# A change to a kernel

A Trainium2 kernel in raw Bass. Each change is traced through the code before it is run; then its result is given, and at the end why.

## The inputs

From the reference program:

~~~python
kernel_name = 'mk_gnn_preln_d2_gnn_r8_d3d61d'
~~~

The reference program's inputs, by name, type and shape:

~~~text
x: float32 [1250, 1024]
src: int32 [20000]
dst: int32 [20000]
edge_weight: float32 [20000]
L0_gnn_wenc: float32 [500, 1024]
L0_gnn_benc: float32 [500]
L0_gnn_wdec: float32 [1024, 500]
L0_gnn_bdec: float32 [1024]
L0_gnn_conv_weight: float32 [500, 500]
L0_gnn_lin_weight: float32 [500, 500]
L1_gnn_W: float32 [1024, 1024]
L1_gnn_b: float32 [1024]
~~~

## The kernel

This version passes the check below. Parts that the changes do not touch are left out, as marked.

~~~python
from contextlib import ExitStack
import concourse.bass as bass
from concourse import mybir
ALU = mybir.AluOpType
ACT = mybir.ActivationFunctionType
AX = mybir.AxisListType.X
F32 = mybir.dt.float32
F32R = mybir.dt.float32r
F16 = mybir.dt.float16
BF16 = mybir.dt.bfloat16
I32 = mybir.dt.int32
U32 = mybir.dt.uint32
NODES, D, F, EDGES = 1250, 1024, 500, 20000
P = 125
T = NODES // P
KD = D // 128
KF = F // P
W = 25
NW = NODES // W
WC = W * T
WT = P // W
B = 2 * P
NB = NODES // B
BW = B // W
ALIGN = 32
SLOTS = 4
ROW = SLOTS * 128
CH = EDGES // P
RING = 8
UNITS = 13
STG = 4
XBANKS = 6
AFTER = 3
LATE = 1
ZRING = 9
HSCALE = 1024.0
MAGIC = 12582912.0
EPS = 1e-5
KEY, SLO, WHI, WLO = range(4)
def schedule():
    def norms(b):
        return [("stats", 2 * b), ("stats", 2 * b + 1), ("norm", 2 * b), ("norm", 2 * b + 1)]
    steps = norms(0) + [("edges",), ("hot", 0), ("hot", 1)]
# ... lines 44 to 53 left out
    cost = {"stats": 1.2, "norm": 0.4, "cut": 0.6, "t": 0.8, "e": 2.5, "g": 3.0, "load": 0.0}
# ... lines 55 to 64 left out
    for i in range(AFTER):
        steps += [("cut", "wl", k) for k in range(KF) if k % AFTER == i]
# ... lines 67 to 77 left out
    for t in range(T):
        steps += [("p", t), ("stats1", t)]
        counts = [("counts", t + 1)] + [("c", t + 1, q) for q in range(3)] if t + 1 < T - LATE else []
        steps += counts[:2] + [("norm1", t)] + counts[2:]
        steps += [("h1lo", t)]
    steps += [("load", "w1")]
    for t in range(T - LATE, T):
        steps += [("counts", t)] + [("c", t, q) for q in range(3)]
# ... lines 86 to 97 left out
def build(nc, x, rows_src, rows_dst, rows_w, nat_src, nat_dst, nat_w,
          wenc, benc, wdec, bdec, wconv, wlin, w1, b1, out):
    adj = nc.dram_tensor("adj_scratch", (P, NW, 2 * WC), F32).ap()
    x1d = nc.dram_tensor("x1_scratch", (NODES, D), F32).ap()
    x_t = x.rearrange("(t p) d -> p t d", p=P)
    x1_t = x1d.rearrange("(t p) d -> p t d", p=P)
    out_t = out.rearrange("(t p) d -> p t d", p=P)
    STEPS = schedule()
    banks_of = {}
    accs, his, n_bank = {}, {}, 0
    for s in STEPS:
        if s[0] in "tegspczo" or s[0] in ("bias",):
            names = {"s": [(*s, f) for f in range(KF)] if s[0] == "s" else None,
                     "p": [(*s, i) for i in range(2)], "o": [(*s, i) for i in range(2)]}.get(s[0]) or [s]
            for g in names:
                accs[g] = len(accs)
                banks_of[g] = accs[g] % XBANKS
                if s[0] in "tegscz":
                    his[g] = len(his)
    cuts = {s: i for i, s in enumerate([s for s in STEPS if s[0] == "cut"])}
    with ExitStack() as ctx:
        base = (nc.sbuf_base + 31) // 32 * 32
        def at(name, shape, dt, off):
            assert base + off <= nc.sbuf_usable_end
            return nc.alloc_sbuf_tensor_at(name, shape, dt, offset=base + off)
        def sem(name):
            return ctx.enter_context(nc.semaphore(name))
        top = [0]
        def small(name, shape, dt):
            n = 1
            for s in shape[1:]:
                n *= s
            off = top[0]
            top[0] += (n * (2 if dt in (F16, BF16) else 4) + 31) // 32 * 32
            return at(name, shape, dt, off)
        ident = small("ident", [128, 128], F32)
        lane = small("lane", [128, 128], F32)
        pcol = small("pcol", [128, 1], F32)
        ones = small("ones", [128, 2], F32)
        bd_bc = small("bd_bc", [P, D], F32)
        b1_bc = small("b1_bc", [P, D], F32)
        benc_c = small("benc_c", [P, KF], F32)
        stats = small("stats", [P, 2, 2, 6], F32)
        mv = small("mv", [P, T, 2], F32)
        std = small("std", [P, T], F32)
        rstd = small("rstd", [P, T], F32)
        nbias = small("nbias", [P, T], F32)
# ... lines 145 to 155 left out
        iota128 = small("iota128", [128, 128], F16)
        iota250 = small("iota250", [128, WC], F16)
        wbase = small("wbase", [NW, 1], F32)
        cols = small("cols", [128, 4, SLOTS, NW], F32)
# ... lines 160 to 164 left out
        CST = 20480
        assert top[0] <= CST, top[0]
        R1, R2, R3, R4, R5, R6, R7 = CST, 61440, 93440, 125440, 165440, 181440, 201920
        KEEP = 209920
        h0 = at("h0", [P, T, D], F32, R1)
        we = [at(f"we{i}", [128, KD, F], F32R, R2 + 16000 * i) for i in range(2)]
        h0T = [[at(f"h0T{b}{i}", [128, KD, B], F32R, R3 + 16000 * b + 8000 * i) for i in range(2)] for b in range(2)]
        hT = [at(f"hT{i}", [P, KF, NODES], F32R, R4 + 20000 * i) for i in range(2)]
        wc = [at(f"wc{i}", [P, KF, F], F32R, R5 + 8000 * i) for i in range(2)]
        sig = at("sig", [P, 2, B], F32, KEEP)
# ... lines 175 to 177 left out
        nat_i = at("nat_i", [P, CH], I32, R4 + 2048 * 11)
        nat_f = [at(f"nat_f{i}", [P, CH], F32, R4 + 2048 * 11 + 640 * (1 + i)) for i in range(4)]
        nat_a = at("nat_a", [P, CH, NW // 10], BF16, R4 + 2048 * 11 + 3200)
        nat_b = at("nat_b", [P, CH, 10], BF16, R4 + 2048 * 11 + 4800)
        below_i = at("below_i", [NW // 10, 10, NW], F32, R4 + 2048 * 11 + 8000)
        below = at("below", [NW // 10, 10, NW], F32, R4 + 2048 * 11 + 10016)
        hist = at("hist", [NW // 10, 10], F32, R4 + 2048 * 11 + 12032)
        o_key = at("o_key", [128, RING, WC], F32R, R6)
        o_src = [at(f"o_src{i}", [128, RING, 128], F32R, R6 + RING * WC * 4 + RING * 512 * i) for i in range(3)]
# ... lines 187 to 190 left out
        wl = [at(f"wl{i}", [P, KF, F], F32R, R2 + 8000 * i) for i in range(2)]
        st = [at("st_hi", [P, KF, NODES], F32R, R2 + 16000), at("st_lo", [P, KF, NODES], F32R, R5)]
        oU = R2 + 16000 + 20000
# ... lines 194 to 196 left out
        x1 = at("x1", [P, 2, D], F32, R1 + 25024)
        craw = [at("craw0", [P, WT, W, T], F32, R5 + 20000 + 20480), at("craw1", [P, WT, W, T], F32, R1 + 25024 + 8192)]
        wd = [at("wd_hi", [P, KF, D], F32R, oU), at("wd_lo", [P, KF, D], F32R, R1 + 40320)]
        hr = at("hr", [P, D], F32, oU + 16384)
        h1 = [at("h1_hi", [P, T, D], F16, R5 - 25024 - 20480), at("h1_lo", [P, T, D], F16, R5 + 20000)]
        oW = R1 + 25024
# ... lines 203 to 206 left out
        cut_of = {
            "we": (at("we_raw", [128, KD, F], F32, R2 + 16000), we),
            "wc": (at("wc_raw", [P, KF, F], F32, R5 + 8000), wc),
            "wl": (at("wl_raw", [P, KF, F], F32, R2 + 8000), wl),
            "wd": (at("wd_raw", [P, KF, D], F32, R1 + 40320), wd),
            "w1": (at("w1_raw", [128, KD, D], F32, oW + 32768), w1s),
        }
        assert oW + 65536 + 8192 <= R5 - 25024 - 20480 and R1 + 25024 + 8192 + 5024 <= R1 + 40320
        bank = [ctx.enter_context(nc.psum_tensor(f"bank{i}", [128, 512], F32)) for i in range(8)]
        wbank = bank[XBANKS:]
        GEN_STEPS = 7
        nat_in = sem("nat_in")
# ... lines 219 to 221 left out
        cut_in = {n: sem(f"{n}_in") for n in ("we", "wc", "wl", "wd", "w1_first", "w1_second")}
        raw_in = [sem(f"raw_in{i}") for i in range(2)]
        craw_in = [sem(f"craw_in{i}") for i in range(2)]
        xb_in = [sem(f"xb_in{i}") for i in range(2)]
        xo_in = [sem(f"xo_in{i}") for i in range(2)]
        stage_out = [sem(f"stage_out{i}") for i in range(STG)]
        x1_out = [sem(f"x1_out{i}") for i in range(2)]
# ... lines 229 to 231 left out
        onehots_nat = sem("onehots_nat")
        hist_ready = sem("hist_ready")
        hist_copied = sem("hist_copied")
# ... lines 235 to 238 left out
        cols_ready = sem("cols_ready")
        cap_acc = sem("cap_acc")
        missed_ready = sem("missed_ready")
        src_ready = sem("src_ready")
# ... lines 243 to 250 left out
        hi_ready = sem("hi_ready")
        bank_free = sem("bank_free")
        cut_hi = sem("cut_hi")
        cut_ready = sem("cut_ready")
# ... lines 255 to 259 left out
        relu_ready = sem("relu_ready")
# ... lines 261 to 263 left out
        xb_ready = sem("xb_ready")
        h1_ready = sem("h1_ready")
# ... lines 266 to 280 left out
        def acc_done(eng, g):
            eng.wait_ge(acc_ready, accs[g] + 1)
        def hi_done(eng, g):
            eng.wait_ge(hi_ready, his[g] + 1)
        def read_done(eng, g):
            eng.wait_ge(bank_free, accs[g] + 1)
        def cut_done(eng, name, k):
            eng.wait_ge(cut_ready, cuts["cut", name, k] + 1)
        def loaded(eng, name, k):
            if name == "w1":
                name = "w1_first" if k < KD // 2 else "w1_second"
            eng.wait_ge(cut_in[name], 16)
        def z_free(eng, b, k):
            i = b * KD + k - ZRING
            if i >= 0:
                acc_done(eng, ("o", 2 * (i // KD) + 1, 1))
        def unit_free(eng, u):
            n, k = divmod(u, T)
            if k == T - 1:
                acc_done(eng, ("s", n, KF - 1))
            else:
                eng.wait_ge(unit_used, n * (T - 1) + k + 1)
        @block.sync
        def _(sp):
            sp.dma_start(nat_i[:], nat_dst).then_inc(nat_in, 16)
            for t in range(T):
                sp.dma_start(h0[:, t, :], x_t[:, t, :]).then_inc(x_in[t], 16)
                if t == 3:
                    sp.dma_start(cut_of["we"][0][:], wenc.rearrange("(k p) f -> p k f", p=128)).then_inc(cut_in["we"], 16)
            sp.dma_start(benc_c[:], benc).then_inc(small_in, 16)
            sp.dma_start(bd_bc[:], bdec.broadcast_to([P, D])).then_inc(small_in, 16)
            sp.dma_start(b1_bc[:], b1.broadcast_to([P, D])).then_inc(small_in, 16)
            sp.dma_start(cut_of["wc"][0][:], wconv.rearrange("(k p) f -> p k f", p=P)).then_inc(cut_in["wc"], 16)
            def load_raw(n):
                if n >= 2:
                    sp.wait_ge(unit_ready, T * (n - 1))
                sp.dma_start(raw[:, n % 2, :, :, :].rearrange("p w d s -> p w (d s)"),
                             adj[:, BW * n:BW * (n + 1), WC:2 * WC]).then_inc(raw_in[n % 2], 16)
            def load_x(t):
                if t >= 2:
                    sp.wait_ge(x1_out[t % 2], 16 * (t // 2))
                    sp.wait_ge(relu_ready, T + t - 1)
                sp.dma_start(x1[:, t % 2, :], x_t[:, t, :]).then_inc(xb_in[t % 2], 16)
            def load_counts(k):
                if k >= 2:
                    acc_done(sp, ("c", k - 2, 2))
                sp.dma_start(craw[k % 2][:].rearrange("p w d s -> p w (d s)"),
                             adj[:, WT * k:WT * (k + 1), 0:WC]).then_inc(craw_in[k % 2], 16)
            for s in STEPS:
                if s[0] == "win":
# ... lines 331 to 360 left out
                elif s[0] == "s" and s[1] == NB - 1:
                    sp.wait_ge(unit_used, (NB - 1) * (T - 1) + 1)
                    sp.dma_start(cut_of["wd"][0][:], wdec.rearrange("(k p) f -> p k f", p=P)).then_inc(cut_in["wd"], 16)
                    load_counts(0)
                    acc_done(sp, ("s", NB - 1, KF - 1))
# ... lines 366 to 368 left out
                elif s[0] == "norm1":
                    t = s[1]
                    read_done(sp, ("p", t, 1))
                    sp.dma_start(x1_t[:, t, :], x1[:, t % 2, :]).then_inc(x1_out[t % 2], 16)
                    if t + 2 < T:
                        load_x(t + 2)
                elif s[0] == "c" and s[2] == 2 and s[1] + 2 < T:
                    load_counts(s[1] + 2)
                elif s[0] == "o":
                    t = s[1]
                    if t == 0:
                        for i in range(2):
                            sp.wait_ge(x1_out[i], 16 * (T // 2))
                        sp.wait_ge(h1_ready, T)
                    if t >= 2:
                        sp.wait_ge(out_done[t % 2], 16 * (t // 2))
                    sp.dma_start(xo[:, t % 2, :], x1_t[:, t, :]).then_inc(xo_in[t % 2], 16)
                    if t >= 1:
                        read_done(sp, ("o", t - 1, 1))
# ... lines 388 to 393 left out
        def _(pool):
            def iota(o, pattern, first, step):
                nc.gpsimd.iota(o, pattern, base=first, channel_multiplier=step,
                               allow_small_or_imprecise_dtypes=True).then_inc(iotas, 1)
            iota(lane[:], [[1, 128]], 0, 0)
            iota(pcol[:], [[0, 1]], 0, 1)
            iota(below_i[:], [[-1, 10], [1, NW]], 0, -10)
            iota(wbase[:], [[0, 1]], 0, -10 * W)
            iota(iota128[:], [[1, 128]], 0, 0)
            iota(iota250[:], [[1, WC]], 0, 0)
            nc.gpsimd.memset(epsc[:], EPS).then_inc(iotas, 1)
            nc.gpsimd.memset(ones[:], 1.0).then_inc(iotas, 1)
            nc.gpsimd.memset(dacc[:], 0.0).then_inc(iotas, 1)
            pool.wait_ge(starts_ready, 1)
            for o, a in ((ei[0], rows_src), (ei[1], rows_dst), (er[0], rows_w)):
                nc.gpsimd.indirect_dma_start(o[:], None, a, bass.IndirectOffsetOnAxis(ap=start[:], axis=0)).then_inc(rows_in, 16)
            pool.wait_ge(iotas, 9)
            for s in STEPS:
                if s[0] == "win":
                    w = s[1]
                    pool.wait_ge(stage_ready, w + 1)
                    if w:
                        pool.wait_ge(deg_sum, w)
                    nc.gpsimd.tensor_tensor(dacc[:], dacc[:], stage[:, w % STG, 0:WC], ALU.add).then_inc(deg_sum, 1)
                elif s[0] == "general":
                    pool.wait_ge(missed_ready, 1)
                    m = pool.value_load(missed[0:1, 0:1], min_val=0, max_val=1)
                    with pool.If(m != 0):
                        pool.wait_ge(deg_sum, NW)
                        nc.gpsimd.memset(dacc[:], 0.0).then_inc(gen_deg, 1)
                        with pool.Fori(0, NW) as w:
                            pool.wait_ge(gen_deg, w + 1)
                            pool.wait_ge(gen_stage, w + 1)
                            nc.gpsimd.tensor_tensor(dacc[:], dacc[:], stage[:, 0, 0:WC], ALU.add).then_inc(gen_deg, 1)
                        pool.wait_ge(gen_deg, NW + 1)
                    pool.wait_ge(deg_sum, NW)
                    nc.gpsimd.tensor_copy(ones[:, 1:2], ones[:, 0:1]).then_inc(deg_ready, 1)
                elif s[0] == "p":
                    t = s[1]
                    pool.wait_ge(small_in, 48)
                    pool.wait_ge(xb_in[t % 2], 16 * (t // 2 + 1))
                    nc.gpsimd.tensor_tensor(x1[:, t % 2, :], x1[:, t % 2, :], bd_bc[:], ALU.add).then_inc(xb_ready, 1)
                elif s[0] == "counts":
                    k = s[1]
                    pool.wait_ge(craw_in[k % 2], 16 * (k // 2 + 1))
                    diag = craw[k % 2][:, :, :, k].rearrange("p w d -> p (w d)")
                    nc.gpsimd.tensor_tensor(diag, diag, ident[0:P, 0:P], ALU.add).then_inc(diag_ready, 1)
                elif s[0] == "o":
                    t = s[1]
                    pool.wait_ge(xo_in[t % 2], 16 * (t // 2 + 1))
                    pool.wait_ge(bt_ready, t + 1)
                    nc.gpsimd.tensor_tensor(xo[:, t % 2, :], xo[:, t % 2, :], bt[:], ALU.add).then_inc(xo_ready, 1)
        @block.scalar
        def _(act):
            for s in STEPS:
# ... lines 449 to 461 left out
                elif s[0] == "cut":
                    raw_w, parts = cut_of[s[1]]
                    loaded(act, s[1], s[2])
                    if s[1:] == ("w1", 0):
                        acc_done(act, ("c", T - 1, 2))
                        for i in range(2):
                            act.wait_ge(x1_out[i], 16 * (T // 2))
                        act.wait_ge(h1_ready, T)
                    if s[1:] == ("wd", 0):
                        acc_done(act, ("s", NB - 1, KF - 1))
                    nc.scalar.copy(parts[0][:, s[2], :], raw_w[:, s[2], :]).then_inc(cut_hi, 1)
                elif s[0] == "t":
                    b, q = s[1:]
# ... lines 475 to 477 left out
                    nc.scalar.copy(h0T[b % 2][0][:, 2 * q:2 * q + 2, :],
                                   bank[banks_of[s]][:, 0:2 * B].rearrange("p (k n) -> p k n", k=2)).then_inc(hi_ready, 1)
                elif s[0] == "e":
                    b, f = s[1:]
# ... lines 482 to 484 left out
                    if (b, f) == (0, 0):
                        act.wait_ge(cols_ready, 1)
# ... lines 487 to 489 left out
                    nc.scalar.activation(sig[:, i, :], ps, ACT.Sigmoid, bias=benc_c[:, f:f + 1])
                    nc.scalar.activation(hT[0][:, f, B * b:B * (b + 1)], ps, ACT.Sigmoid,
                                         bias=benc_c[:, f:f + 1]).then_inc(hi_ready, 1)
                elif s[0] == "g":
                    t = s[1]
                    acc_done(act, s)
                    if t == 0:
                        acc_done(act, ("t", NB - 1, KD // 2 - 1))
                    nc.scalar.copy(g_[0][:, t, :], bank[banks_of[s]][0:P, 0:F]).then_inc(hi_ready, 1)
                elif s[0] == "hot":
                    w = s[1]
# ... lines 501 to 539 left out
                elif s[0] == "s":
                    n = s[1]
                    for f in range(KF):
                        g = ("s", n, f)
                        acc_done(act, g)
                        nc.scalar.copy(st[0][:, f, B * n:B * (n + 1)], bank[banks_of[g]][0:P, 0:B]).then_inc(hi_ready, 1)
                elif s[0] == "norm1":
                    t = s[1]
                    act.wait_ge(rstd_ready, T + t + 1)
                    if t >= 1:
                        act.wait_ge(h1_ready, t)
                    nc.scalar.activation(hr[:], x1[:, t % 2, :], ACT.Relu, bias=nbias[:, t:t + 1],
                                         scale=rstd[:, t:t + 1])
                    nc.scalar.activation(h1[0][:, t, :], x1[:, t % 2, :], ACT.Relu, bias=nbias[:, t:t + 1],
                                         scale=rstd[:, t:t + 1]).then_inc(relu_ready, 1)
                elif s[0] == "c":
                    k, q = s[1:]
# ... lines 557 to 571 left out
        def _(dve):
            chain = [0]
            v = nc.vector
            def link(ins):
                chain[0] += 1
                ins.then_inc(vec, 1)
                dve.wait_ge(vec, chain[0])
            def divide(o, tmp, a, n):
                link(v.tensor_scalar(tmp, a, 1.0 / n, -(n - 1) / (2.0 * n), ALU.mult, ALU.add))
                link(v.tensor_scalar(o, tmp, MAGIC, MAGIC, ALU.add, ALU.subtract))
            def statistics(t, src):
                for i in range(2):
                    ins = v.bn_stats(stats[:, t % 2, i, :], src[:, 512 * i:512 * (i + 1)])
                link(ins)
                v.bn_aggr(mv[:, t, :], stats[:, t % 2, :, :].rearrange("p a b -> p (a b)")).then_inc(mv_ready, 1)
            def norm(t, scaled):
                dve.wait_ge(mv_ready, T * scaled + t + 1)
                dve.wait_ge(std_ready, T * scaled + t + 1)
                r, m = rstd[:, t:t + 1], nbias[:, t:t + 1]
                link(v.reciprocal(r, std[:, t:t + 1]))
                if scaled:
                    link(v.tensor_tensor(r, r, dis_s[:, t:t + 1], ALU.mult))
                v.scalar_tensor_tensor(m, mv[:, t, 0:1], -1.0, r, ALU.mult, ALU.mult).then_inc(rstd_ready, 1)
            dve.wait_ge(iotas, 9)
            link(v.tensor_scalar(ident[:], lane[:], pcol[:], None, ALU.is_equal))
            link(v.tensor_scalar(below[:], below_i[:], 0.0, None, ALU.is_gt))
            dve.wait_ge(nat_in, 16)
            link(v.tensor_copy(nat_f[0][:], nat_i[:]))
            divide(nat_f[1][:], nat_f[2][:], nat_f[0][:], W)
            divide(nat_f[3][:], nat_f[2][:], nat_f[1][:], 10)
            link(v.scalar_tensor_tensor(nat_f[2][:], nat_f[3][:], -10.0, nat_f[1][:], ALU.mult, ALU.add))
            v.tensor_tensor(nat_a[:], nat_f[3][:].unsqueeze(2).broadcast_to([P, CH, NW // 10]),
                            lane[0:P, 0:NW // 10].unsqueeze(1).broadcast_to([P, CH, NW // 10]), ALU.is_equal)
            v.tensor_tensor(nat_b[:], nat_f[2][:].unsqueeze(2).broadcast_to([P, CH, 10]),
                            lane[0:P, 0:10].unsqueeze(1).broadcast_to([P, CH, 10]), ALU.is_equal).then_inc(onehots_nat, 1)
            dve.wait_ge(hist_ready, 1)
            v.tensor_copy(hist[:], bank[0][0:NW // 10, 0:10]).then_inc(hist_copied, 1)
            dve.wait_ge(starts_acc, 1)
            link(v.tensor_scalar(start_f[:], bank[1][0:NW, 0:1], 1.0 / ALIGN, -(ALIGN - 1) / (2.0 * ALIGN), ALU.mult, ALU.add))
            link(v.tensor_scalar(start_f[:], start_f[:], MAGIC, MAGIC, ALU.add, ALU.subtract))
            v.tensor_copy(start[:], start_f[:]).then_inc(starts_ready, 1)
            for s in STEPS:
# ... lines 614 to 618 left out
                elif s[0] == "cut":
                    raw_w, parts = cut_of[s[1]]
                    dve.wait_ge(cut_hi, cuts[s] + 1)
                    v.tensor_tensor(parts[1][:, s[2], :], raw_w[:, s[2], :], parts[0][:, s[2], :].bitcast(F32),
                                    ALU.subtract).then_inc(cut_ready, 1)
# ... lines 624 to 648 left out
                elif s[0] == "hot":
                    w = s[1]
                    for j in range(SLOTS):
                        p = w * SLOTS + j
                        r = p % RING
                        if p >= RING:
                            dve.wait_ge(pair_used, p - RING + 1)
                        slo = cols[:, SLO, j, w:w + 1]
                        v.tensor_scalar(o_src[0][:, r, :], iota128[:], slo, None, ALU.is_equal).then_inc(src_ready, 1)
                        if j % 2 == 0:
                            v.tensor_scalar(o_src[1][:, r, :], iota128[:], slo, cols[:, WHI, j, w:w + 1], ALU.is_equal, ALU.mult)
                        v.tensor_scalar(o_key[:, r, :], iota250[:], cols[:, KEY, j, w:w + 1], None,
                                        ALU.is_equal).then_inc(pair_ready, 1)
                elif s[0] == "t":
                    b, q = s[1:]
                    hi_done(dve, s)
                    v.tensor_tensor(h0T[b % 2][1][:, 2 * q:2 * q + 2, :],
                                    bank[banks_of[s]][:, 0:2 * B].rearrange("p (k n) -> p k n", k=2),
                                    h0T[b % 2][0][:, 2 * q:2 * q + 2, :].bitcast(F32), ALU.subtract).then_inc(bank_free, 1)
                elif s[0] == "e":
                    b, f = s[1:]
                    hi_done(dve, s)
                    v.tensor_tensor(hT[1][:, f, B * b:B * (b + 1)], sig[:, (b * KF + f) % 2, :],
                                    hT[0][:, f, B * b:B * (b + 1)].bitcast(F32), ALU.subtract).then_inc(bank_free, 1)
                elif s[0] == "g":
                    hi_done(dve, s)
# ... lines 675 to 683 left out
                        def glink(ins):
                            n[0] += 1
                            ins.then_inc(gen_fields, 1)
                            dve.wait_ge(gen_fields, n[0])
# ... lines 688 to 738 left out
                elif s[0] == "p":
                    t = s[1]
                    dve.wait_ge(xb_ready, t + 1)
                    for i in range(2):
                        g = ("p", t, i)
                        acc_done(dve, g)
                        ins = v.tensor_tensor(x1[:, t % 2, 512 * i:512 * (i + 1)], bank[banks_of[g]][0:P, :],
                                              x1[:, t % 2, 512 * i:512 * (i + 1)], ALU.add).then_inc(bank_free, 1)
                elif s[0] == "stats1":
                    read_done(dve, ("p", s[1], 1))
                    statistics(s[1], x1[:, s[1] % 2, :])
                elif s[0] == "norm1":
                    norm(s[1], 1)
                elif s[0] == "h1lo":
                    t = s[1]
                    dve.wait_ge(relu_ready, T + t + 1)
                    v.tensor_tensor(h1[1][:, t, :], hr[:], h1[0][:, t, :], ALU.subtract).then_inc(h1_ready, 1)
                elif s[0] == "c":
# ... lines 757 to 783 left out
        def _(pe):
            def take(g):
                if accs[g] >= XBANKS:
                    pe.wait_ge(bank_free, accs[g] - XBANKS + 1)
                return bank[banks_of[g]]
            def product(o, lhs, rhs, first, last):
                pe.matmul(o, lhs[0], rhs[0], start=first, stop=False, skip_group_check=True)
                pe.matmul(o, lhs[0], rhs[1], start=False, stop=False, skip_group_check=True)
                return pe.matmul(o, lhs[1], rhs[0], start=False, stop=last, skip_group_check=True)
            def layer1(parts):
                for s in STEPS[STEPS.index(("flag",)) + 1:]:
# ... lines 795 to 805 left out
                    elif s[0] == "z":
                        b, f = s[1:]
                        o = take(s)[:, 0:B]
                        pe.wait_ge(h1_ready, T)
                        for k in range(T):
                            for part in parts:
# ... lines 812 to 830 left out
            pe.wait_ge(onehots_nat, 1)
            for c in range(CH):
                ins = pe.matmul(bank[0][0:NW // 10, 0:10], nat_a[:, c, :], nat_b[:, c, :], start=(c == 0), stop=(c == CH - 1))
            ins.then_inc(hist_ready, 1)
            pe.wait_ge(hist_copied, 1)
            for c in range(10):
                ins = pe.matmul(bank[1][0:NW, 0:1], below[:, c, :], hist[:, c:c + 1], start=(c == 0), stop=(c == 9))
# ... lines 838 to 897 left out
                        def pair(k, first):
                            pe.wait_ge(gen_pair, k + 1)
                            key, o = o_key[0:P, 0, :], wbank[0]
                            pe.matmul(o[:, 0:WC], o_src[0][0:P, 0, :], key, start=first, stop=False, skip_group_check=True)
                            pe.matmul(o[:, WC:2 * WC], o_src[1][0:P, 0, :], key, start=False, stop=False, skip_group_check=True)
                            pe.matmul(o[:, WC:2 * WC], o_src[2][0:P, 0, :], key, start=False, stop=False,
                                      skip_group_check=True).then_inc(gen_used, 1)
# ... lines 905 to 961 left out
def kernel(**inputs):
# ... lines 963 to 966 left out
    def rows(v, pad):
        v = np.concatenate([v, np.full(ROW + ALIGN, pad, v.dtype)])
        return np.ascontiguousarray(np.lib.stride_tricks.sliding_window_view(v, ROW)[0:EDGES + ALIGN:ALIGN])
    def natural(v):
        return np.ascontiguousarray(v.reshape(P, CH))
    arrays = {
        "x": a["x"],
        "rows_src": rows(a["src"], 0), "rows_dst": rows(a["dst"], -1), "rows_w": rows(a["edge_weight"], 0),
        "nat_src": natural(a["src"]), "nat_dst": natural(a["dst"]), "nat_w": natural(a["edge_weight"]),
# ... lines 976 to 981 left out
    args = [nc.dram_tensor(n, v.shape, mybir.dt.from_np(v.dtype), kind="ExternalInput").ap() for n, v in arrays.items()]
    out = nc.dram_tensor("out", (NODES, D), F32, kind="ExternalOutput").ap()
# ... lines 984 to 987 left out
~~~

## The check

Each version is built for the chip and then run in the instruction-level simulator with its race detector on. The run must end, and the outputs must be finite and agree with the reference within bounds. A version can fail by a data race, a semaphore race, a deadlock, NaN or inf, wrong values, a read of memory that it has not written, or a refusal by the build. The simulator fills memory that was never written with NaN and refuses most reads of bytes that still belong to an earlier tile. The race detector takes semaphore waits and drains, with what follows from them, as order. Queue order serves between TensorE's matmuls and transposes, except in the row-tile case below; on another engine it does not order a compute instruction's write after an earlier compute instruction's read, whatever the distance. It also counts as data races, when nothing orders them, two engines on one PSUM bank and 32-partition quadrant, reads included; two matmuls from different row tiles of one tiling mode into one bank and quadrant; and two Pool instructions in which different Q7 cores both read or both write the same 16 partitions, the cores being counted from each operand's start partition. A wait on an engine's compute instruction covers its earlier compute instructions. Most reads of SBUF or PSUM bytes last written under another tensor's name are refused, padding included.

## Change 1, to the kernel above

~~~diff
--- before.py
+++ after.py
@@ -25,13 +25,15 @@
 ALIGN = 32
 SLOTS = 4
 ROW = SLOTS * 128
+HC = EDGES // ALIGN // P
 CH = EDGES // P
 RING = 8
 UNITS = 13
 STG = 4
 XBANKS = 6
 AFTER = 3
-LATE = 1
+LATE = 2
+XRING = 3
 ZRING = 9
 HSCALE = 1024.0
 MAGIC = 12582912.0
@@ -51,7 +53,7 @@
     dense += [("load", "wl")]
     dense += [("cut", "wc", k) for k in range(KF)]
     dense += [("g", t) for t in range(T - AFTER)]
-    cost = {"stats": 1.2, "norm": 0.4, "cut": 0.6, "t": 0.8, "e": 2.5, "g": 3.0, "load": 0.0}
+    cost = {"stats": 3.0, "norm": 0.4, "cut": 0.6, "t": 0.8, "e": 2.5, "g": 3.0, "load": 0.0}
     total, spent, w = sum(cost[s[0]] for s in dense), 0.0, 0
     for s in dense + [("end",)]:
         while w < NW and (w * total <= spent * NW or s[0] == "end"):
@@ -77,12 +79,15 @@
     steps += [("cut", "wd", k) for k in range(KF // 2, KF)]
     for t in range(T):
         steps += [("p", t), ("stats1", t)]
-        counts = [("counts", t + 1)] + [("c", t + 1, q) for q in range(3)] if t + 1 < T - LATE else []
-        steps += counts[:2] + [("norm1", t)] + counts[2:]
-        steps += [("h1lo", t)]
-    steps += [("load", "w1")]
-    for t in range(T - LATE, T):
-        steps += [("counts", t)] + [("c", t, q) for q in range(3)]
+        k = t + 1 if t + 1 < T - LATE else T - LATE if t == T - 1 else None
+        if k is not None:
+            steps += [("counts", k)] + [("c", k, q) for q in range(3)]
+        steps += [("norm1", t)]
+        if t:
+            steps += [("h1lo", t - 1)]
+    for k in range(T - LATE + 1, T):
+        steps += [("counts", k)] + [("c", k, q) for q in range(3)]
+    steps += [("h1lo", T - 1), ("load", "w1")]
     steps += [("flag",), ("bias",)]
     for b in range(NB):
         for k in range(1 if b else 0, KD):
@@ -95,7 +100,7 @@
             steps += [("z", b + 1, 0)]
         steps += [("o", 2 * b + j) for j in range(2)]
     return steps
-def build(nc, x, rows_src, rows_dst, rows_w, nat_src, nat_dst, nat_w,
+def build(nc, x, rows_src, rows_dst, rows_w, heads_dst, nat_src, nat_dst, nat_w,
           wenc, benc, wdec, bdec, wconv, wlin, w1, b1, out):
     adj = nc.dram_tensor("adj_scratch", (P, NW, 2 * WC), F32).ap()
     x1d = nc.dram_tensor("x1_scratch", (NODES, D), F32).ap()
@@ -112,7 +117,7 @@
             for g in names:
                 accs[g] = len(accs)
                 banks_of[g] = accs[g] % XBANKS
-                if s[0] in "tegscz":
+                if s[0] in "tgscz":
                     his[g] = len(his)
     cuts = {s: i for i, s in enumerate([s for s in STEPS if s[0] == "cut"])}
     with ExitStack() as ctx:
@@ -175,13 +180,10 @@
         ei = [at(f"ei{i}", [NW, ROW], I32, R4 + 2048 * i) for i in range(2)]
         er = [at(f"er{i}", [NW, ROW], F32, R4 + 2048 * (2 + i)) for i in range(5)]
         fld = at("fld", [NW, 4, ROW], F32, R4 + 2048 * 7)
-        nat_i = at("nat_i", [P, CH], I32, R4 + 2048 * 11)
-        nat_f = [at(f"nat_f{i}", [P, CH], F32, R4 + 2048 * 11 + 640 * (1 + i)) for i in range(4)]
-        nat_a = at("nat_a", [P, CH, NW // 10], BF16, R4 + 2048 * 11 + 3200)
-        nat_b = at("nat_b", [P, CH, 10], BF16, R4 + 2048 * 11 + 4800)
-        below_i = at("below_i", [NW // 10, 10, NW], F32, R4 + 2048 * 11 + 8000)
-        below = at("below", [NW // 10, 10, NW], F32, R4 + 2048 * 11 + 10016)
-        hist = at("hist", [NW // 10, 10], F32, R4 + 2048 * 11 + 12032)
+        heads_i = at("heads_i", [P, HC], I32, R4 + 2048 * 11)
+        heads = at("heads", [P, HC], F32, R4 + 2048 * 11 + 32)
+        firsts = at("firsts", [P, NW], F32, R4 + 2048 * 11 + 64)
+        before = at("before", [P, HC, NW], F32, R4 + 2048 * 11 + 288)
         o_key = at("o_key", [128, RING, WC], F32R, R6)
         o_src = [at(f"o_src{i}", [128, RING, 128], F32R, R6 + RING * WC * 4 + RING * 512 * i) for i in range(3)]
         stage = at("stage", [P, STG, 2 * WC], F32, R7)
@@ -194,10 +196,9 @@
         units = [at(f"unit{i}", [P, UNITS, B], F32R, oU + (UNITS * B * 4 + 31) // 32 * 32 * i) for i in range(2)]
         raw = at("raw", [P, 2, BW, W, T], F32, R5 + 20000)
         a2 = [at("a2_hi", [P, T, NODES], F16, R1), at("a2_lo", [P, T, NODES], F16, R5 - 25024)]
-        x1 = at("x1", [P, 2, D], F32, R1 + 25024)
-        craw = [at("craw0", [P, WT, W, T], F32, R5 + 20000 + 20480), at("craw1", [P, WT, W, T], F32, R1 + 25024 + 8192)]
+        x1 = at("x1", [P, XRING, D], F32, R1 + 25024)
+        craw = [at("craw0", [P, WT, W, T], F32, R5 + 20000 + 20480), at("craw1", [P, WT, W, T], F32, oU + 16384)]
         wd = [at("wd_hi", [P, KF, D], F32R, oU), at("wd_lo", [P, KF, D], F32R, R1 + 40320)]
-        hr = at("hr", [P, D], F32, oU + 16384)
         h1 = [at("h1_hi", [P, T, D], F16, R5 - 25024 - 20480), at("h1_lo", [P, T, D], F16, R5 + 20000)]
         oW = R1 + 25024
         w1s = [at("w1_hi", [128, KD, D], F32R, oW), at("w1_lo", [128, KD, D], F32R, oW + 32768)]
@@ -211,27 +212,25 @@
             "wd": (at("wd_raw", [P, KF, D], F32, R1 + 40320), wd),
             "w1": (at("w1_raw", [128, KD, D], F32, oW + 32768), w1s),
         }
-        assert oW + 65536 + 8192 <= R5 - 25024 - 20480 and R1 + 25024 + 8192 + 5024 <= R1 + 40320
+        assert oW + 65536 + 8192 <= R5 - 25024 - 20480 and R1 + 25024 + 12288 <= R1 + 40320
         bank = [ctx.enter_context(nc.psum_tensor(f"bank{i}", [128, 512], F32)) for i in range(8)]
         wbank = bank[XBANKS:]
         GEN_STEPS = 7
-        nat_in = sem("nat_in")
+        heads_in = sem("heads_in")
+        before_ready = sem("before_ready")
         rows_in = sem("rows_in")
         small_in = sem("small_in")
         x_in = [sem(f"x_in{t}") for t in range(T)]
         cut_in = {n: sem(f"{n}_in") for n in ("we", "wc", "wl", "wd", "w1_first", "w1_second")}
         raw_in = [sem(f"raw_in{i}") for i in range(2)]
         craw_in = [sem(f"craw_in{i}") for i in range(2)]
-        xb_in = [sem(f"xb_in{i}") for i in range(2)]
+        xb_in = [sem(f"xb_in{i}") for i in range(XRING)]
         xo_in = [sem(f"xo_in{i}") for i in range(2)]
         stage_out = [sem(f"stage_out{i}") for i in range(STG)]
-        x1_out = [sem(f"x1_out{i}") for i in range(2)]
+        x1_out = [sem(f"x1_out{i}") for i in range(XRING)]
         out_done = [sem(f"out_done{i}") for i in range(2)]
         iotas = sem("iotas")
         vec = sem("vec")
-        onehots_nat = sem("onehots_nat")
-        hist_ready = sem("hist_ready")
-        hist_copied = sem("hist_copied")
         starts_acc = sem("starts_acc")
         starts_ready = sem("starts_ready")
         fields_ready = sem("fields_ready")
@@ -251,7 +250,9 @@
         hi_ready = sem("hi_ready")
         bank_free = sem("bank_free")
         cut_hi = sem("cut_hi")
-        cut_ready = sem("cut_ready")
+        cut_ready = {n: sem(f"{n}_ready") for n in ("we", "wc", "wl", "wd", "w1")}
+        sig_ready = sem("sig_ready")
+        hT_hi_ready = sem("hT_hi_ready")
         mv_ready = sem("mv_ready")
         std_ready = sem("std_ready")
         deg_sums = sem("deg_sums")
@@ -262,6 +263,7 @@
         unit_ready = sem("unit_ready")
         unit_used = sem("unit_used")
         xb_ready = sem("xb_ready")
+        h1_hi_ready = sem("h1_hi_ready")
         h1_ready = sem("h1_ready")
         diag_ready = sem("diag_ready")
         deg_large = sem("deg_large")
@@ -285,7 +287,12 @@
         def read_done(eng, g):
             eng.wait_ge(bank_free, accs[g] + 1)
         def cut_done(eng, name, k):
-            eng.wait_ge(cut_ready, cuts["cut", name, k] + 1)
+            eng.wait_ge(cut_ready[name], k + 1)
+        def cut_lo(eng, ops, s):
+            raw_w, parts = cut_of[s[1]]
+            eng.wait_ge(cut_hi, cuts[s] + 1)
+            ops.tensor_tensor(parts[1][:, s[2], :], raw_w[:, s[2], :], parts[0][:, s[2], :].bitcast(F32),
+                              ALU.subtract).then_inc(cut_ready[s[1]], 1)
         def loaded(eng, name, k):
             if name == "w1":
                 name = "w1_first" if k < KD // 2 else "w1_second"
@@ -302,7 +309,7 @@
                 eng.wait_ge(unit_used, n * (T - 1) + k + 1)
         @block.sync
         def _(sp):
-            sp.dma_start(nat_i[:], nat_dst).then_inc(nat_in, 16)
+            sp.dma_start(heads_i[:], heads_dst).then_inc(heads_in, 16)
             for t in range(T):
                 sp.dma_start(h0[:, t, :], x_t[:, t, :]).then_inc(x_in[t], 16)
                 if t == 3:
@@ -317,10 +324,9 @@
                 sp.dma_start(raw[:, n % 2, :, :, :].rearrange("p w d s -> p w (d s)"),
                              adj[:, BW * n:BW * (n + 1), WC:2 * WC]).then_inc(raw_in[n % 2], 16)
             def load_x(t):
-                if t >= 2:
-                    sp.wait_ge(x1_out[t % 2], 16 * (t // 2))
-                    sp.wait_ge(relu_ready, T + t - 1)
-                sp.dma_start(x1[:, t % 2, :], x_t[:, t, :]).then_inc(xb_in[t % 2], 16)
+                if t >= XRING:
+                    sp.wait_ge(h1_ready, t - XRING + 1)
+                sp.dma_start(x1[:, t % XRING, :], x_t[:, t, :]).then_inc(xb_in[t % XRING], 16)
             def load_counts(k):
                 if k >= 2:
                     acc_done(sp, ("c", k - 2, 2))
@@ -366,19 +372,21 @@
                     load_x(0)
                     load_counts(1)
                     load_x(1)
-                elif s[0] == "norm1":
+                    load_x(2)
+                elif s[0] == "p":
                     t = s[1]
                     read_done(sp, ("p", t, 1))
-                    sp.dma_start(x1_t[:, t, :], x1[:, t % 2, :]).then_inc(x1_out[t % 2], 16)
-                    if t + 2 < T:
-                        load_x(t + 2)
+                    sp.dma_start(x1_t[:, t, :], x1[:, t % XRING, :]).then_inc(x1_out[t % XRING], 16)
+                elif s[0] == "h1lo":
+                    if s[1] + XRING < T:
+                        load_x(s[1] + XRING)
                 elif s[0] == "c" and s[2] == 2 and s[1] + 2 < T:
                     load_counts(s[1] + 2)
                 elif s[0] == "o":
                     t = s[1]
                     if t == 0:
-                        for i in range(2):
-                            sp.wait_ge(x1_out[i], 16 * (T // 2))
+                        for i in range(XRING):
+                            sp.wait_ge(x1_out[i], 16 * len(range(i, T, XRING)))
                         sp.wait_ge(h1_ready, T)
                     if t >= 2:
                         sp.wait_ge(out_done[t % 2], 16 * (t // 2))
@@ -397,7 +405,7 @@
                                allow_small_or_imprecise_dtypes=True).then_inc(iotas, 1)
             iota(lane[:], [[1, 128]], 0, 0)
             iota(pcol[:], [[0, 1]], 0, 1)
-            iota(below_i[:], [[-1, 10], [1, NW]], 0, -10)
+            iota(firsts[:], [[W, NW]], 0, 0)
             iota(wbase[:], [[0, 1]], 0, -10 * W)
             iota(iota128[:], [[1, 128]], 0, 0)
             iota(iota250[:], [[1, WC]], 0, 0)
@@ -409,6 +417,14 @@
                 nc.gpsimd.indirect_dma_start(o[:], None, a, bass.IndirectOffsetOnAxis(ap=start[:], axis=0)).then_inc(rows_in, 16)
             pool.wait_ge(iotas, 9)
             for s in STEPS:
+                if s[0] == "cut" and s[1] in ("we", "wc", "wl"):
+                    cut_lo(pool, nc.gpsimd, s)
+                if s[0] == "e":
+                    b, f = s[1:]
+                    pool.wait_ge(sig_ready, b * KF + f + 1)
+                    if (b, f) == (0, 0):
+                        pool.wait_ge(cols_ready, 1)
+                    nc.gpsimd.tensor_copy(hT[0][:, f, B * b:B * (b + 1)], sig[:, (b * KF + f) % 2, :]).then_inc(hT_hi_ready, 1)
                 if s[0] == "win":
                     w = s[1]
                     pool.wait_ge(stage_ready, w + 1)
@@ -431,8 +447,8 @@
                 elif s[0] == "p":
                     t = s[1]
                     pool.wait_ge(small_in, 48)
-                    pool.wait_ge(xb_in[t % 2], 16 * (t // 2 + 1))
-                    nc.gpsimd.tensor_tensor(x1[:, t % 2, :], x1[:, t % 2, :], bd_bc[:], ALU.add).then_inc(xb_ready, 1)
+                    pool.wait_ge(xb_in[t % XRING], 16 * (t // XRING + 1))
+                    nc.gpsimd.tensor_tensor(x1[:, t % XRING, :], x1[:, t % XRING, :], bd_bc[:], ALU.add).then_inc(xb_ready, 1)
                 elif s[0] == "counts":
                     k = s[1]
                     pool.wait_ge(craw_in[k % 2], 16 * (k // 2 + 1))
@@ -464,8 +480,6 @@
                     loaded(act, s[1], s[2])
                     if s[1:] == ("w1", 0):
                         acc_done(act, ("c", T - 1, 2))
-                        for i in range(2):
-                            act.wait_ge(x1_out[i], 16 * (T // 2))
                         act.wait_ge(h1_ready, T)
                     if s[1:] == ("wd", 0):
                         acc_done(act, ("s", NB - 1, KF - 1))
@@ -482,14 +496,10 @@
                     i = (b * KF + f) % 2
                     acc_done(act, s)
                     act.wait_ge(small_in, 48)
-                    if (b, f) == (0, 0):
-                        act.wait_ge(cols_ready, 1)
                     if b * KF + f >= 2:
                         read_done(act, ("e", *divmod(b * KF + f - 2, KF)))
                     ps = bank[banks_of[s]][0:P, 0:B]
-                    nc.scalar.activation(sig[:, i, :], ps, ACT.Sigmoid, bias=benc_c[:, f:f + 1])
-                    nc.scalar.activation(hT[0][:, f, B * b:B * (b + 1)], ps, ACT.Sigmoid,
-                                         bias=benc_c[:, f:f + 1]).then_inc(hi_ready, 1)
+                    nc.scalar.activation(sig[:, i, :], ps, ACT.Sigmoid, bias=benc_c[:, f:f + 1]).then_inc(sig_ready, 1)
                 elif s[0] == "g":
                     t = s[1]
                     acc_done(act, s)
@@ -546,11 +556,12 @@
                 elif s[0] == "norm1":
                     t = s[1]
                     act.wait_ge(rstd_ready, T + t + 1)
-                    if t >= 1:
-                        act.wait_ge(h1_ready, t)
-                    nc.scalar.activation(hr[:], x1[:, t % 2, :], ACT.Relu, bias=nbias[:, t:t + 1],
-                                         scale=rstd[:, t:t + 1])
-                    nc.scalar.activation(h1[0][:, t, :], x1[:, t % 2, :], ACT.Relu, bias=nbias[:, t:t + 1],
+                    tile = x1[:, t % XRING, :]
+                    nc.scalar.activation(h1[0][:, t, :], tile, ACT.Relu, bias=nbias[:, t:t + 1],
+                                         scale=rstd[:, t:t + 1]).then_inc(h1_hi_ready, 1)
+                    act.wait_ge(h1_hi_ready, t + 1)
+                    act.wait_ge(x1_out[t % XRING], 16 * (t // XRING + 1))
+                    nc.scalar.activation(tile, tile, ACT.Relu, bias=nbias[:, t:t + 1],
                                          scale=rstd[:, t:t + 1]).then_inc(relu_ready, 1)
                 elif s[0] == "c":
                     k, q = s[1:]
@@ -594,21 +605,12 @@
                 v.scalar_tensor_tensor(m, mv[:, t, 0:1], -1.0, r, ALU.mult, ALU.mult).then_inc(rstd_ready, 1)
             dve.wait_ge(iotas, 9)
             link(v.tensor_scalar(ident[:], lane[:], pcol[:], None, ALU.is_equal))
-            link(v.tensor_scalar(below[:], below_i[:], 0.0, None, ALU.is_gt))
-            dve.wait_ge(nat_in, 16)
-            link(v.tensor_copy(nat_f[0][:], nat_i[:]))
-            divide(nat_f[1][:], nat_f[2][:], nat_f[0][:], W)
-            divide(nat_f[3][:], nat_f[2][:], nat_f[1][:], 10)
-            link(v.scalar_tensor_tensor(nat_f[2][:], nat_f[3][:], -10.0, nat_f[1][:], ALU.mult, ALU.add))
-            v.tensor_tensor(nat_a[:], nat_f[3][:].unsqueeze(2).broadcast_to([P, CH, NW // 10]),
-                            lane[0:P, 0:NW // 10].unsqueeze(1).broadcast_to([P, CH, NW // 10]), ALU.is_equal)
-            v.tensor_tensor(nat_b[:], nat_f[2][:].unsqueeze(2).broadcast_to([P, CH, 10]),
-                            lane[0:P, 0:10].unsqueeze(1).broadcast_to([P, CH, 10]), ALU.is_equal).then_inc(onehots_nat, 1)
-            dve.wait_ge(hist_ready, 1)
-            v.tensor_copy(hist[:], bank[0][0:NW // 10, 0:10]).then_inc(hist_copied, 1)
+            dve.wait_ge(heads_in, 16)
+            link(v.tensor_copy(heads[:], heads_i[:]))
+            v.tensor_tensor(before[:], heads[:].unsqueeze(2).broadcast_to([P, HC, NW]),
+                            firsts[:].unsqueeze(1).broadcast_to([P, HC, NW]), ALU.is_lt).then_inc(before_ready, 1)
             dve.wait_ge(starts_acc, 1)
-            link(v.tensor_scalar(start_f[:], bank[1][0:NW, 0:1], 1.0 / ALIGN, -(ALIGN - 1) / (2.0 * ALIGN), ALU.mult, ALU.add))
-            link(v.tensor_scalar(start_f[:], start_f[:], MAGIC, MAGIC, ALU.add, ALU.subtract))
+            link(v.tensor_scalar(start_f[:], bank[1][0:NW, 0:1], -1.0, 0.0, ALU.add, ALU.max))
             v.tensor_copy(start[:], start_f[:]).then_inc(starts_ready, 1)
             for s in STEPS:
                 if s[0] == "stats":
@@ -617,10 +619,8 @@
                 elif s[0] == "norm":
                     norm(s[1], 0)
                 elif s[0] == "cut":
-                    raw_w, parts = cut_of[s[1]]
-                    dve.wait_ge(cut_hi, cuts[s] + 1)
-                    v.tensor_tensor(parts[1][:, s[2], :], raw_w[:, s[2], :], parts[0][:, s[2], :].bitcast(F32),
-                                    ALU.subtract).then_inc(cut_ready, 1)
+                    if s[1] in ("wd", "w1"):
+                        cut_lo(dve, v, s)
                 elif s[0] == "edges":
                     dve.wait_ge(rows_in, 48)
                     sf, df, a, b, wt = er[1][:], er[2][:], er[3][:], er[4][:], er[0][:]
@@ -653,10 +653,13 @@
                         r = p % RING
                         if p >= RING:
                             dve.wait_ge(pair_used, p - RING + 1)
-                        slo = cols[:, SLO, j, w:w + 1]
-                        v.tensor_scalar(o_src[0][:, r, :], iota128[:], slo, None, ALU.is_equal).then_inc(src_ready, 1)
+                        v.tensor_scalar(o_src[0][:, r, :], iota128[:], cols[:, SLO, j, w:w + 1], None,
+                                        ALU.is_equal).then_inc(src_ready, 1)
+                    for j in range(SLOTS):
+                        r = (w * SLOTS + j) % RING
                         if j % 2 == 0:
-                            v.tensor_scalar(o_src[1][:, r, :], iota128[:], slo, cols[:, WHI, j, w:w + 1], ALU.is_equal, ALU.mult)
+                            v.tensor_scalar(o_src[1][:, r, :], iota128[:], cols[:, SLO, j, w:w + 1],
+                                            cols[:, WHI, j, w:w + 1], ALU.is_equal, ALU.mult)
                         v.tensor_scalar(o_key[:, r, :], iota250[:], cols[:, KEY, j, w:w + 1], None,
                                         ALU.is_equal).then_inc(pair_ready, 1)
                 elif s[0] == "t":
@@ -667,7 +670,7 @@
                                     h0T[b % 2][0][:, 2 * q:2 * q + 2, :].bitcast(F32), ALU.subtract).then_inc(bank_free, 1)
                 elif s[0] == "e":
                     b, f = s[1:]
-                    hi_done(dve, s)
+                    dve.wait_ge(hT_hi_ready, b * KF + f + 1)
                     v.tensor_tensor(hT[1][:, f, B * b:B * (b + 1)], sig[:, (b * KF + f) % 2, :],
                                     hT[0][:, f, B * b:B * (b + 1)].bitcast(F32), ALU.subtract).then_inc(bank_free, 1)
                 elif s[0] == "g":
@@ -742,17 +745,17 @@
                     for i in range(2):
                         g = ("p", t, i)
                         acc_done(dve, g)
-                        ins = v.tensor_tensor(x1[:, t % 2, 512 * i:512 * (i + 1)], bank[banks_of[g]][0:P, :],
-                                              x1[:, t % 2, 512 * i:512 * (i + 1)], ALU.add).then_inc(bank_free, 1)
+                        ins = v.tensor_tensor(x1[:, t % XRING, 512 * i:512 * (i + 1)], bank[banks_of[g]][0:P, :],
+                                              x1[:, t % XRING, 512 * i:512 * (i + 1)], ALU.add).then_inc(bank_free, 1)
                 elif s[0] == "stats1":
                     read_done(dve, ("p", s[1], 1))
-                    statistics(s[1], x1[:, s[1] % 2, :])
+                    statistics(s[1], x1[:, s[1] % XRING, :])
                 elif s[0] == "norm1":
                     norm(s[1], 1)
                 elif s[0] == "h1lo":
                     t = s[1]
                     dve.wait_ge(relu_ready, T + t + 1)
-                    v.tensor_tensor(h1[1][:, t, :], hr[:], h1[0][:, t, :], ALU.subtract).then_inc(h1_ready, 1)
+                    v.tensor_tensor(h1[1][:, t, :], x1[:, t % XRING, :], h1[0][:, t, :], ALU.subtract).then_inc(h1_ready, 1)
                 elif s[0] == "c":
                     k, q = s[1:]
                     c0, c1 = 4 * P * q, min(4 * P * (q + 1), NODES)
@@ -806,8 +809,8 @@
                     elif s[0] == "z":
                         b, f = s[1:]
                         o = take(s)[:, 0:B]
-                        pe.wait_ge(h1_ready, T)
                         for k in range(T):
+                            pe.wait_ge(h1_ready, k + 1)
                             for part in parts:
                                 for i in range(2):
                                     ins = pe.matmul(o, h1[i][:, k, 128 * f:128 * (f + 1)], a2[part][:, k, B * b:B * (b + 1)],
@@ -828,13 +831,9 @@
                                 ins = product(o, [z[j][:, slot, c:c + P] for j in range(2)],
                                               [w1s[j][:, k, 512 * i:512 * (i + 1)] for j in range(2)], k == 0, k == KD - 1)
                             ins.then_inc(acc_ready, 1)
-            pe.wait_ge(onehots_nat, 1)
-            for c in range(CH):
-                ins = pe.matmul(bank[0][0:NW // 10, 0:10], nat_a[:, c, :], nat_b[:, c, :], start=(c == 0), stop=(c == CH - 1))
-            ins.then_inc(hist_ready, 1)
-            pe.wait_ge(hist_copied, 1)
-            for c in range(10):
-                ins = pe.matmul(bank[1][0:NW, 0:1], below[:, c, :], hist[:, c:c + 1], start=(c == 0), stop=(c == 9))
+            pe.wait_ge(before_ready, 1)
+            for c in range(HC):
+                ins = pe.matmul(bank[1][0:NW, 0:1], before[:, c, :], ones[0:P, 0:1], start=(c == 0), stop=(c == HC - 1))
             ins.then_inc(starts_acc, 1)
             for s in STEPS:
                 if s[0] == "edges":
@@ -972,6 +971,7 @@
     arrays = {
         "x": a["x"],
         "rows_src": rows(a["src"], 0), "rows_dst": rows(a["dst"], -1), "rows_w": rows(a["edge_weight"], 0),
+        "heads_dst": np.ascontiguousarray(a["dst"][::ALIGN].reshape(P, HC)),
         "nat_src": natural(a["src"]), "nat_dst": natural(a["dst"]), "nat_w": natural(a["edge_weight"]),
         "wenc": np.ascontiguousarray(a["L0_gnn_wenc"].T), "benc": np.ascontiguousarray(a["L0_gnn_benc"].reshape(KF, P).T),
         "wdec": np.ascontiguousarray(a["L0_gnn_wdec"].T), "bdec": a["L0_gnn_bdec"].reshape(1, D),
~~~

### Trace

1. The diff in order.
- Constants: adds `HC = 5`, sets `LATE = 2`, adds `XRING = 3`.
- Schedule: `stats` costs 3.0. The counts are reordered, and `h1lo` trails `norm1` by one tile.
- `his` loses `e`.
- The histogram tensors become `heads_i`, `heads`, `firsts`, `before`.
- `x1` gets three slots, `craw1` moves to `oU + 16384`, and `hr` goes.
- Semaphores: `cut_ready` is split per weight. `sig_ready`, `hT_hi_ready` and `h1_hi_ready` are new.
- SP: `x1` stores move to `p`, and reloads move to `h1lo`.
- Pool: takes the low cuts of `we`, `wc`, `wl`, and the `hT` high copy.
- ACT: one sigmoid, and an in-place ReLU.
- DVE: new starts, and a two-pass `hot`.
- PE: `z` waits for `h1_ready` per k, and the starts take five matmuls.
- Host: adds `heads_dst`.

2. Starts. 20000 // 32 // 125 = 5 and 5 * 125 = 625 heads. With sorted destinations and c edges below 25w, the head count is ceil(c/32). `-1.0, 0.0, ALU.add, ALU.max` gives floor(c/32), or one row less when c is a nonzero multiple of 32. That row still begins before the window, and a shortfall at its end belongs to the retained `missed` mechanism, whose test is left out. Past the common offset R4 + 22528, the bytes are `heads_i` 0..20, `heads` 32..52, `firsts` 64..264 and `before` 288..1288, all disjoint. Six iotas and three memsets still make 9. DVE waits for 9 before reading `firsts`, and `before_ready` carries that order to PE's read of `ones`.

3. Can `hT` overwrite the edge scratch too early? Pool writes `hT[0]` after `sig_ready` and, at (0,0), `cols_ready`, the wait removed from ACT. DVE then waits for `hT_hi_ready`. For `before`, PE's reads precede `starts_acc`, which DVE waits on. ACT reuses a `sig` slot after `read_done` of two units earlier. That follows both DVE's read and Pool's read, so the chain is closed. The sigmoid's PSUM read is also complete before DVE increments `bank_free`. All operands of the new Pool instructions are in SBUF, so the PSUM prohibition is not met.

4. `hot`. For window w, the four waits reach at most `pair_used >= 4w-4`, which only needs pairs of windows up to w-2. For w=2 the threshold is 4. Pair 4w+j still uses slot (4w+j)%8, so the first pass neither overwrites a live slot nor waits for its own window.

5. `x1` storage. It ends at R1 + 25024 + 12288 = R1 + 37312, below `wd_lo` at R1 + 40320. `craw1` is 5 * 25 * 10 * 4 = 5000 bytes at 113824..118824, above `wd_hi` and below `h1_hi` at 119936. It overlaps `unit1`, but `load_counts(1)` follows `acc_done(sp, ("s", NB - 1, KF - 1))`.

6. `x1` life. Tile 0 is loaded, Pool adds the bias, DVE adds both halves, and SP stores it after `read_done`. The first ACT ReLU reads it. The second writes it after `h1_hi_ready >= 1` and `x1_out[0] >= 16`. DVE's `bn_stats` reads lie behind `rstd_ready`. `load_x(3)` waits for `h1_ready >= 1`, after DVE's last read. Tile 9 uses slot 0 and waits for `h1_ready >= 7`; its store gives that slot's semaphore 64. The final SP waits are 64, 48, 48. ACT no longer waits for `x1_out` before `w1`, but its nine earlier tile waits and the last one cover all stores.

7. Count schedule. t=0..6 emits k=1..7, t=9 emits 8, and the tail emits 9. `load_counts(8)` and `(9)` are issued at c(6,2) and c(7,2). PE's `z` at k waits for `h1_ready >= k+1`. DVE's c(k) precedes `h1lo(k)`, for k=8 and k=9 as well. The inner c waits are left out, but the high/low eviction is not moved. Reuse of `craw1` bytes late in the kernel is also behind `h1lo(9)`, placed after c(9).

8. Cuts now run on two engines for the low part. ACT still increments `cut_hi` in list order, and `cut_lo` waits for that list index. Each per-name semaphore has a single incrementing engine: Pool for `we`, `wc`, `wl`, DVE for `wd`, `w1`. Two producers do not meet on one semaphore.

9. Does a threshold of k+1 mean that chunk k is finished? For `wl` the printed schedule is `for i in range(AFTER)` with `k % AFTER == i`, KF=4 and AFTER=3. i=0 emits chunks 0 and 3, i=1 emits 1, i=2 emits 2. The order is 0, 3, 1, 2. The old wait used `cuts["cut", name, k] + 1` and followed that order. The new `eng.wait_ge(cut_ready[name], k + 1)` does not:
- k=0 waits for 1: chunk 0 is done.
- k=1 waits for 2: chunks 0 and 3 are done, chunk 1 need not be.
- k=2 waits for 3: chunks 0, 3, 1 are done, chunk 2 need not be.
- k=3 waits for 4: all are done.

10. Is that gap closed elsewhere? A consumer that waits chunk by chunk before each product reads `wl[1][:, 1, :]` while Pool's subtract may be writing it. ACT's `cut_hi` does not prove Pool's low part complete, and the DVE increments seen in `bank_free` do not depend on these Pool cuts. A PE wait before the first read, for all four or for a later Pool increment such as `deg_ready` placed after the cuts, would close it. The PE lines that read `wl` and the placement of `general` are left out, so this remains conditional.

11. Deadlock. Shared work keeps the order of `STEPS`. Pool's `e` waits on ACT's same step, DVE on Pool's, and `h1lo(t-1)` needs only the ReLU of t-1. No printed cycle appears.

12. Weighing. Ring, starts and sigmoid hand-off close on printed lines, and late counts do apart from the inner c waits, which are left out. The one printed mismatch is the `wl` order 0, 3, 1, 2 against a wait that assumes 0, 1, 2, 3. If consumed per chunk, it would be reported as PE reading bytes that Pool writes, unordered, even where timing gives right values. That is the likeliest first failure. A pass would need a hidden order such as those of step 10.

Verdict before the run: it fails with a data race (chance of passing: 42 in 100).

### Result

The version failed with a data race.

~~~text
RaceCondition: Single-core race (core 0)
READ(wl0_123) without proper synchronization with prior op WRITE(wl0_123) which is Activation instruction #433, but this READ is only synchronized with Activation instructions through #431.
Prior Instruction I-1728 : ACT TensorCopy wait:S[wl_in]>=16 out=[dt.float32r@wl0_123_set+500:[[2000, 125], [1, 500]]] in=[dt.float32@wl_raw_147_set+500:[[2000, 125], [1, 500]]]  update:S[cut_hi]++1
Current Instruction I-5900 :  PE Matmult wait:S[wl_ready]>=2 out=[dt.float32@bank2_set:[[512, 125], [1, 250]]] in=[dt.float32r@hT0_88_set+1250:[[5000, 125], [1, 250]], dt.float32r@wl0_123_set+500:[[2000, 125], [1, 125]]] start_tensor_calc=False stop_tensor_calc=False tile_size=(128, 128) tile_position=(0, 0) 
~~~

## Trying a fix

Step 9 of the trace found it. PE #I-5900 waits `wl_ready` >=2, met by chunks 0 and 3, and reads chunk 1 (`+500`) of `wl0_123`. The unordered write is the high copy, Activation #433 (I-1728); PE's order reaches only #431. The wait needs the chunk's rank in cut order.

~~~diff
--- before.py
+++ after.py
@@ -288,5 +288,6 @@
             eng.wait_ge(bank_free, accs[g] + 1)
         def cut_done(eng, name, k):
-            eng.wait_ge(cut_ready[name], k + 1)
+            last = cuts["cut", name, k]
+            eng.wait_ge(cut_ready[name], sum(c[1] == name and i <= last for c, i in cuts.items()))
         def cut_lo(eng, ops, s):
             raw_w, parts = cut_of[s[1]]
~~~

For `wl` the thresholds become 1, 3, 4, 2 for chunks 0, 1, 2, 3. Each covers the Pool subtract of its own chunk, and through `cut_hi` the ACT copy before it. No threshold exceeds the four increments, and each wait ends at its own chunk's cut as the old list wait did, so a new deadlock is unlikely. The remaining risk is a second fault in the later `x1` ring or late counts, whose left-out waits are likely unchanged. Chance of passing: 77 in 100.

The patched version passed the check.

The run confirms that waits by rank remove the reported race and that no second fault shows in the simulator; the patched version was not run on a chip. The patch cures the fault: each count now reaches the named chunk's own cut, as the list index did. It keeps the per-name semaphores and the split between Pool and DVE, and gives up nothing of the change. The `k % AFTER == i` line, made to emit ascending chunks, was another place to mend.

## Why change 1 failed

Where one engine's compute instructions make all the increments of a semaphore, a wait for n proves its first n increments in the order in which that engine makes them, whatever chunk the waiter has in mind. For `wl`, a count of 2 therefore proves chunks 0 and 3; the message shows PE reading chunk 1 behind that count. The passing kernel was safe in the same order because its wait used `cuts["cut", name, k] + 1`, the real list index, on a semaphore with one producer.

A chip could be harmed too: the overview page of the Trainium skill says that engines run in parallel and synchronize only through semaphores. PE may multiply by stale bytes, though no run shows it.

The trace in hindsight. Step 9 decided it. Step 12's "PE reading bytes that Pool writes" is false for the reported pair: the writer is ACT, on `wl0`. Step 10 looked only at `wl[1]`, although the same gap leaves the high copy unordered.

The result settles step 10's doubt, which rested on left-out lines: PE waits with threshold 2 before it reads chunk 1, and nothing hidden supplies the missing order. The patched version supports the closures of the ring, starts, sigmoid and counts in the simulator only.

To carry over. When a wait by position in a shared order becomes a per-name count of k+1, list the order in which the schedule emits that name's chunks, and check both the high and the low writer against each count.
